# A change to a kernel

A Trainium2 kernel in Tile for eight cores. Each change is traced through the code before it is run; then its result is given, and at the end why.

## The inputs

From the reference program:

~~~python
kernel_name = 'mk_decoder_preln_d1_seqx_r4_a7534c'
~~~

The reference program's inputs, by name, type and shape, before any split over the cores:

~~~text
x: bfloat16 [16, 256, 512]
ctx_2048: bfloat16 [16, 256, 512]
mask_Bx1x2048_fk1: bfloat16 [16, 1, 512]
L0_attn_w_q: bfloat16 [512, 2048]
L0_attn_w_kv: bfloat16 [512, 1024]
L0_attn_w_dense: bfloat16 [2048, 512]
L0_xattn_Wq: bfloat16 [256, 256]
L0_xattn_bq: bfloat16 [256]
L0_xattn_Wk: bfloat16 [256, 256]
L0_xattn_bk: bfloat16 [256]
L0_xattn_Wv: bfloat16 [256, 256]
L0_xattn_bv: bfloat16 [256]
L0_ffn_Wg: bfloat16 [8, 512]
L0_ffn_W1: bfloat16 [8, 256, 512]
L0_ffn_W2: bfloat16 [8, 512, 256]
L0_ffn_W3: bfloat16 [8, 256, 512]
L0_ffn_bias: bfloat16 [8]
~~~

## The kernel

This version passes the check below.

~~~python
import concourse.bass as bass
import concourse.tile as tile
from concourse import mybir
BF = mybir.dt.bfloat16
HF = mybir.dt.float16
F32 = mybir.dt.float32
ALU = mybir.AluOpType
ACT = mybir.ActivationFunctionType
AX = mybir.AxisListType
CORES = ("core_a", "core_b", "hbm")
def input_shard_spec():
    return {
        "x": (CORES, None, None),
        "ctx_2048": (CORES, None, None),
        "mask_Bx1x2048_fk1": (CORES, None, None),
        "L0_ffn_W1": (CORES, None, None),
        "L0_ffn_W2": (CORES, None, None),
        "L0_ffn_W3": (CORES, None, None),
    }
def kernel(tc, ins, outs):
    nc = tc.nc
    out = outs[0]
    with (
        tc.sbuf_pool(name="const", bufs=1) as cp,
        tc.sbuf_pool(name="wts", bufs=1) as wtp,
        tc.sbuf_pool(name="work", bufs=2) as wp,
        tc.sbuf_pool(name="work1", bufs=1) as w1,
        tc.sbuf_pool(name="ptp", bufs=6) as ptp,
        tc.tile_pool(name="ps", bufs=2, space=bass.MemoryType.PSUM) as pp,
        tc.tile_pool(name="pss", bufs=1, space=bass.MemoryType.PSUM) as sp,
    ):
        body(tc, nc, ins, out, cp, wtp, wp, w1, ptp, pp, sp)
def body(tc, nc, ins, out, cp, wtp, wp, w1, ptp, pp, sp):
    V, A, G, PE = nc.vector, nc.scalar, nc.gpsimd, nc.tensor
    def ps(shape, dt=F32, tag="b"):
        return pp.tile(shape, dt, name="ps_" + tag, tag=tag)
    def load(q, t, src, **kw):
        q.dma_start(out=t, in_=src, **kw)
    x_sb = cp.tile([128, 4, 512], BF, name="x_sb")
    xr = ins["x"].rearrange("b (t p) h -> p (b t) h", p=128)
    wkv = wtp.tile([128, 4, 1024], BF, name="wkv", offset=16384)
    wkvr = ins["L0_attn_w_kv"].rearrange("(k p) e -> p k e", p=128)
    wq = wtp.tile([128, 4, 2048], BF, name="wq", offset=0)
    wqr = ins["L0_attn_w_q"].rearrange("(k p) e -> p k e", p=128)
    wd = cp.tile([128, 16, 512], BF, name="wd")
    wdr = ins["L0_attn_w_dense"].rearrange("(k p) e -> p k e", p=128)
    w13 = w1.tile([128, 4, 512], BF, name="w13", tag="xf")
    w2n = w1.tile([128, 4, 256], BF, name="w2n", tag="hi")
    xw = cp.tile([128, 3, 2, 256], BF, name="xw")
    ctx = cp.tile([128, 4, 512], BF, name="ctx")
    bqk = cp.tile([128, 2, 2], BF, name="bqk")
    bv = cp.tile([128, 256], BF, name="bv")
    mk = cp.tile([128, 8], BF, name="mk")
    wg = cp.tile([8, 512], BF, name="wg")
    eb = cp.tile([128, 8], BF, name="eb")
    S, Q = nc.sync, nc.gpsimd
    load(S, x_sb[:, 0:2, :], xr[:, 0:2, :])
    load(nc.scalar, bqk[:, 0, :], ins["L0_xattn_bq"].rearrange("(m p) -> p m", p=128), allow_slow_non_contiguous=True)
    load(nc.scalar, bqk[:, 1, :], ins["L0_xattn_bk"].rearrange("(m p) -> p m", p=128), allow_slow_non_contiguous=True)
    load(nc.scalar, bv[:], ins["L0_xattn_bv"][None, :].broadcast_to([128, 256]))
    load(nc.scalar, mk[:], ins["mask_Bx1x2048_fk1"].rearrange("b o (t p) -> p (b o t)", p=128), allow_slow_non_contiguous=True)
    load(nc.scalar, wg[:], ins["L0_ffn_Wg"][:, :])
    load(nc.scalar, eb[:], ins["L0_ffn_bias"][None, :].broadcast_to([128, 8]))
    load(S, wkv[:, :, 0:512], wkvr[:, :, 0:512])
    load(S, wkv[:, :, 512:1024], wkvr[:, :, 512:1024])
    for i in range(4):
        load(S, wq[:, :, i * 512:(i + 1) * 512], wqr[:, :, i * 512:(i + 1) * 512])
    for i in range(2):
        load(S, wd[:, i * 8:(i + 1) * 8, :], wdr[:, i * 8:(i + 1) * 8, :])
    load(S, ctx[:], ins["ctx_2048"].rearrange("b (t p) h -> p (b t) h", p=128))
    for i, n in enumerate(["L0_xattn_Wk", "L0_xattn_Wq", "L0_xattn_Wv"]):
        load(S, xw[:, (1, 0, 2)[i]], ins[n].rearrange("(t p) c -> p t c", p=128))
    load(S, x_sb[:, 2:4, :], xr[:, 2:4, :])
    load(S, w13[:, 0:2, :], ins["L0_ffn_W1"].rearrange("e (t p) h -> p (e t) h", p=128))
    load(S, w13[:, 2:4, :], ins["L0_ffn_W3"].rearrange("e (t p) h -> p (e t) h", p=128))
    load(S, w2n[:], ins["L0_ffn_W2"].rearrange("e (t p) h -> p (e t) h", p=128))
    identb = cp.tile([128, 128], BF, name="identb")
    identh = cp.tile([128, 128], HF, name="identh")
    for t in (identb, identh):
        V.memset(t[:], 1.0)
        G.affine_select(out=t[:], in_=t[:], pattern=[[1, 128]], compare_op=ALU.is_equal, fill=0.0, base=0, channel_multiplier=-1)
    mhalf = cp.tile([128, 2], F32, name="mhalf")
    V.memset(mhalf[:], -0.5)
    wed = nc.dram_tensor("wed", [8, 128, 3072], BF)
    def expert_prep():
        mine = w1.tile([128, 3, 1024], BF, name="mine", tag="wbc")
        for j in range(2):
            for half in range(2):
                p = ps([128, 8, 128], BF)
                for i in range(4):
                    k, f = half * 2 + i // 2, i % 2
                    PE.transpose(p[:, i, :], w13[:, j * 2 + f, k * 128:(k + 1) * 128], identb[:])
                yield 0.3
                V.tensor_copy(mine[:, j, half * 512:(half + 1) * 512], p[:, 0:4, :].rearrange("p a b -> p (a b)"))
        p = ps([128, 8, 128], BF)
        for kf in range(2):
            for ht in range(4):
                PE.transpose(p[:, kf * 4 + ht, :], w2n[:, ht, kf * 128:(kf + 1) * 128], identb[:])
        V.tensor_copy(mine[:, 2, :], p[:].rearrange("p a b -> p (a b)"))
        with tc.collective(replica_groups=[list(range(8))], shared_outs=[wed[:]], sems=1) as cc:
            (recv,) = cc.sems
            n = cc.remote_dma_broadcast_einops(wed[:], mine[:].rearrange("p a f -> p (a f)"), remote_sem=recv, repeat="R p f -> S R p f")
            cc.wait_inc(recv, n, acquire=[wed[:]])
        yield 0.5
    def load_experts():
        we = []
        for e in range(8):
            if e < 4:
                t = cp.tile([128, 3, 1024], BF, name=f"we{e}")
            else:
                t = wtp.tile([128, 3, 1024], BF, name=f"we{e}", offset=(e - 4) * 6144)
            nc.sync.dma_start(out=t[:].rearrange("p a f -> p (a f)"), in_=wed[e])
            we.append(t)
        return we
    xwT = cp.tile([128, 3, 2, 256], BF, name="xwT")
    wgT = cp.tile([128, 4, 8], HF, name="wgT")
    xk = cp.tile([128, 2, 2, 2, 512], HF, name="xk")
    xv = cp.tile([128, 2, 4, 16, 17], BF, name="xv")
    bqkf = cp.tile([128, 2, 2], F32, name="bqkf")
    mkf = cp.tile([128, 8], F32, name="mkf")
    ebf = cp.tile([128, 8], F32, name="ebf")
    eo = cp.tile([128, 2], F32, name="eo")
    kb = cp.tile([128, 2, 2], F32, name="kb")
    def cross_prep():
        V.tensor_copy(bqkf[:], bqk[:])
        V.tensor_copy(mkf[:], mk[:])
        V.tensor_copy(ebf[:], eb[:])
        oddi = cp.tile([128, 2], mybir.dt.int32, name="oddi")
        G.iota(oddi[:], pattern=[[0, 2]], base=0, channel_multiplier=1)
        V.tensor_scalar(oddi[:], oddi[:], 16, None, op0=ALU.bitwise_and)
        V.tensor_scalar(eo[:, 1:2], oddi[:, 1:2], 1.0 / 16, None, op0=ALU.mult)
        V.tensor_scalar(eo[:, 0:1], oddi[:, 0:1], -1.0 / 16, 1.0, op0=ALU.mult, op1=ALU.add)
        for par in range(2):
            V.tensor_scalar(kb[:, :, par], bqkf[:, 1, :], eo[:, par:par + 1], None, op0=ALU.mult)
        for i in range(3):
            p = ps([128, 8, 128], BF)
            for kc in range(2):
                for ot in range(2):
                    PE.transpose(p[:, kc * 2 + ot, :], xw[:, i, ot, kc * 128:(kc + 1) * 128], identb[:])
            yield 0.3
            V.tensor_copy(xwT[:, i].rearrange("p a b -> p (a b)"), p[:, 0:4, :].rearrange("p a b -> p (a b)"))
        p = ps([128, 8, 128], BF)
        for k in range(4):
            PE.transpose(p[:, k, 0:8], wg[:, k * 128:(k + 1) * 128], identb[0:8, 0:8])
        V.tensor_copy(wgT[:], p[:, 0:4, 0:8])
    def cross_kv(b):
        V.memset(xv[:, b, :, :, 16:17], 1.0)
        for m in range(2):
            p = ps([128, 512])
            for kc in range(2):
                PE.matmul(p[:], xwT[:, 1, kc, m * 128:(m + 1) * 128], ctx[:, b * 2 + kc, :], start=kc == 0, stop=kc == 1)
            yield 0.5
            for par in range(2):
                V.tensor_scalar(xk[:, b, m, par, :], p[:], eo[:, par:par + 1], kb[:, m, par:par + 1], op0=ALU.mult, op1=ALU.add)
        for st in range(4):
            p = ps([128, 512])
            for kc in range(2):
                PE.matmul(p[:, 0:256], ctx[:, b * 2 + kc, st * 128:(st + 1) * 128], xwT[:, 2, kc, :], start=kc == 0, stop=kc == 1)
            yield 0.3
            V.tensor_tensor(xv[:, b, st, :, 0:16], p[:, 0:256].rearrange("p (h d) -> p h d", d=16), bv[:].rearrange("p (h d) -> p h d", d=16), op=ALU.add)
            G.tensor_scalar(xv[:, b, st], xv[:, b, st], mkf[:, b * 4 + st:b * 4 + st + 1], None, op0=ALU.mult)
    def layernorm(src, dst):
        st6 = wp.tile([128, 2, 6], F32, name="st6")
        mv = wp.tile([128, 2, 2], F32, name="mv")
        ve = wp.tile([128, 2], F32, name="ve")
        rstd = wp.tile([128, 2], F32, name="rstd")
        for t in range(2):
            V.bn_stats(st6[:, t, :], src[:, t, :])
            V.bn_aggr(mv[:, t, :], st6[:, t, :])
        V.tensor_scalar(ve[:], mv[:, :, 1], 1e-5, None, op0=ALU.add)
        G.tensor_tensor(rstd[:], ve[:], mhalf[:], op=ALU.pow)
        for t in range(2):
            V.tensor_scalar(dst[:, t, :], src[:, t, :], mv[:, t, 0:1], rstd[:, t:t + 1], op0=ALU.subtract, op1=ALU.mult)
        return mv, rstd
    def transpose_tokens(src, dst):
        p = ps([128, 8, 128], HF)
        for k in range(4):
            for t in range(2):
                PE.transpose(p[:, k * 2 + t, :], src[:, t, k * 128:(k + 1) * 128], identh[:])
        V.tensor_copy(dst.rearrange("p k t -> p (k t)"), p[:].rearrange("p a b -> p (a b)"))
    x1 = cp.tile([128, 4, 512], F32, name="x1")
    x2 = x1
    ob = x_sb
    sa_scale = 128.0 ** -0.5
    big = cp.tile([128, 8192], HF, name="big")
    def self_attn(b):
        xn = wp.tile([128, 2, 512], HF, name="xn")
        layernorm(x_sb[:, b * 2:b * 2 + 2, :], xn)
        xnT = wp.tile([128, 4, 256], HF, name="xnT")
        transpose_tokens(xn, xnT[:])
        kT = wp.tile([128, 4, 256], HF, name="kT")
        for g2 in range(2):
            p = ps([128, 2, 256], tag="a")
            for g in range(2):
                e = (g2 * 2 + g) * 128
                for k in range(4):
                    PE.matmul(p[:, g, :], wkv[:, k, e:e + 128], xnT[:, k, :], start=k == 0, stop=k == 3)
            yield 1.0
            V.tensor_copy(kT[:, g2 * 2:g2 * 2 + 2, :], p[:])
        v = wp.tile([128, 2, 4, 129], BF, name="v")
        V.memset(v[:, :, :, 128:129], 1.0)
        for t in range(2):
            p = ps([128, 512], tag="a")
            for k in range(4):
                PE.matmul(p[:], xnT[:, k, t * 128:(t + 1) * 128], wkv[:, k, 512:1024], start=k == 0, stop=k == 3)
            yield 1.0
            A.copy(v[:, t, :, 0:128], p[:].rearrange("p (g d) -> p g d", d=128))
        cn = big[:, 0:4096].rearrange("p (t h d) -> p t h d", t=2, h=16)
        for g in range(4):
            qT = wp.tile([128, 4, 256], HF, name="qT")
            for h2 in range(2):
                p = ps([128, 2, 256], tag="a")
                for h in range(2):
                    e = (g * 4 + h2 * 2 + h) * 128
                    for k in range(4):
                        PE.matmul(p[:, h, :], wq[:, k, e:e + 128], xnT[:, k, :], start=k == 0, stop=k == 3)
                yield 1.0
                (A.copy if h2 else V.tensor_copy)(qT[:, h2 * 2:h2 * 2 + 2, :], p[:])
            P0 = wp.tile([128, 4, 256], BF, name="P0")
            P1 = wp.tile([128, 4, 128], BF, name="P1")
            for h2 in range(2):
                p = ps([128, 2, 256])
                hs = slice(h2 * 2, h2 * 2 + 2)
                PE.matmul(p[:], kT[:, g, 0:128], qT[:, hs, :], start=True, stop=True)
                A.activation(P0[:, h2 * 2:h2 * 2 + 2, :], p[:], ACT.Exp, scale=sa_scale)
            p = ps([128, 4, 128])
            PE.matmul(p[:], kT[:, g, 128:256], qT[:, :, 128:256], start=True, stop=True)
            yield 0.9
            A.activation(P1[:], p[:], ACT.Exp, scale=sa_scale)
            G.affine_select(out=P0[:, :, 0:128], in_=P0[:, :, 0:128], pattern=[[0, 4], [1, 128]], compare_op=ALU.is_ge, fill=0.0, base=0, channel_multiplier=-1)
            G.affine_select(out=P1[:], in_=P1[:], pattern=[[0, 4], [1, 128]], compare_op=ALU.is_ge, fill=0.0, base=0, channel_multiplier=-1)
            for t in range(2):
                for h2 in range(2):
                    p = ps([128, 2, 129])
                    for h in range(2):
                        hh = h2 * 2 + h
                        PE.matmul(p[:, h, :], P0[:, hh, t * 128:(t + 1) * 128], v[:, 0, g, :], start=True, stop=t == 0)
                        if t == 1:
                            PE.matmul(p[:, h, :], P1[:, hh, :], v[:, 1, g, :], start=False, stop=True)
                    yield 0.25
                    ri = wp.tile([128, 2, 1], F32, name="ri")
                    V.reciprocal(ri[:], p[:, :, 128:129])
                    V.tensor_tensor(cn[:, t, g * 4 + h2 * 2:g * 4 + h2 * 2 + 2, :], p[:, :, 0:128], ri[:].broadcast_to([128, 2, 128]), op=ALU.mult)
        cT = big[:, 4096:8192].rearrange("p (t h d) -> p t h d", t=2, h=16)
        for t in range(2):
            for hf in range(2):
                p = ps([128, 8, 128], HF)
                for i in range(8):
                    PE.transpose(p[:, i, :], cn[:, t, hf * 8 + i, :], identh[:])
                yield 0.6
                V.tensor_copy(cT[:, t, hf * 8:hf * 8 + 8, :], p[:])
        for t in range(2):
            p = ps([128, 512], tag="a")
            for k in range(16):
                PE.matmul(p[:], cT[:, t, k, :], wd[:, k, :], start=k == 0, stop=k == 15)
                if k % 4 == 3:
                    yield 1.0
            V.tensor_tensor(x1[:, b * 2 + t, :], p[:], x_sb[:, b * 2 + t, :], op=ALU.add)
    def cross_attn(b):
        xn = wp.tile([128, 2, 512], HF, name="xn")
        layernorm(x1[:, b * 2:b * 2 + 2, :], xn)
        q = w1.tile([128, 2, 512], HF, name="q")
        for m in range(2):
            p = ps([128, 512])
            for kc in range(2):
                PE.matmul(p[:], xwT[:, 0, kc, m * 128:(m + 1) * 128], xn[:, kc, :], start=kc == 0, stop=kc == 1)
            yield 0.5
            V.tensor_scalar(q[:, m, :], p[:], bqkf[:, 0, m:m + 1], None, op0=ALU.add)
        on = w1.tile([128, 4, 16, 16], HF, name="on")
        for m in range(2):
            for par in range(2):
                PT = []
                for st in range(4):
                    s = sp.tile([128, 4, 512], F32, name="s")
                    for j in range(4):
                        r = slice(j * 32, j * 32 + 32)
                        PE.matmul(s[:, j, :], xk[r, b, m, par, st * 128:(st + 1) * 128], q[r, m, :], start=True, stop=True)
                    t = ptp.tile([128, 4, 512], BF, name="PT")
                    A.activation(t[:], s[:], ACT.Exp, scale=0.25)
                    PT.append(t)
                    yield 2.0
                p = ps([128, 4, 4, 17])
                for tt in range(4):
                    for j in range(4):
                        for st in range(4):
                            PE.matmul(p[:, tt, j, :], PT[st][:, j, tt * 128:(tt + 1) * 128], xv[:, b, st, m * 8 + j * 2 + par, :], start=st == 0, stop=st == 3)
                    yield 0.4
                ri = wp.tile([128, 4, 4, 1], F32, name="rix")
                V.reciprocal(ri[:], p[:, :, :, 16:17])
                V.tensor_tensor(ri[:], ri[:], mkf[:, b * 4:b * 4 + 4, None, None].broadcast_to([128, 4, 4, 1]), op=ALU.mult)
                for tt in range(4):
                    ov = on[:, tt].rearrange("p (m j r) d -> p m j r d", m=2, j=4)[:, m, :, par, :]
                    V.tensor_tensor(ov, p[:, tt, :, 0:16], ri[:, tt].broadcast_to([128, 4, 16]), op=ALU.mult)
        for ot in range(2):
            p = ps([128, 4, 128], HF)
            for tt in range(4):
                PE.transpose(p[:, tt, :], on[:, tt, ot * 8:ot * 8 + 8, :].rearrange("p h d -> p (h d)"), identh[:])
            yield 0.3
            V.tensor_tensor(x2[:, b * 2 + ot, :], p[:].rearrange("p a b -> p (a b)"), x1[:, b * 2 + ot, :], op=ALU.add)
    def moe(b):
        xf = w1.tile([128, 2, 512], F32, name="xf")
        layernorm(x2[:, b * 2:b * 2 + 2, :], xf)
        hi = w1.tile([128, 2, 512], HF, name="hi")
        lo = w1.tile([128, 2, 512], HF, name="lo")
        A.copy(hi[:], xf[:])
        V.tensor_tensor(lo[:], xf[:], hi[:], op=ALU.subtract)
        hiT = w1.tile([128, 4, 256], HF, name="hiT")
        loT = w1.tile([128, 4, 256], HF, name="loT")
        transpose_tokens(hi, hiT[:])
        transpose_tokens(lo, loT[:])
        yield 1.0
        p = ps([128, 2, 8])
        for t in range(2):
            for i, src in enumerate((hiT, loT)):
                for k in range(4):
                    PE.matmul(p[:, t, :], src[:, k, t * 128:(t + 1) * 128], wgT[:, k, :], start=i == 0 and k == 0, stop=i == 1 and k == 3)
        yield 0.4
        r = wp.tile([128, 2, 8], F32, name="r")
        A.activation(r[:], p[:], ACT.Exp, scale=-1.0)
        V.tensor_scalar(r[:], r[:], 1.0, None, op0=ALU.add)
        V.reciprocal(r[:], r[:])
        sc = wp.tile([128, 2, 8], F32, name="sc")
        V.tensor_tensor(sc[:], r[:], ebf[:, None, :].broadcast_to([128, 2, 8]), op=ALU.add)
        mx = wp.tile([128, 2, 8], F32, name="mx")
        wsel = wp.tile([128, 2, 8], F32, name="wsel")
        den = wp.tile([128, 2], F32, name="den")
        for t in range(2):
            V.max(mx[:, t, :], sc[:, t, :])
            V.scalar_tensor_tensor(wsel[:, t, :], sc[:, t, :], mx[:, t, 1:2], r[:, t, :], op0=ALU.is_ge, op1=ALU.mult)
        V.reduce_sum(den[:], wsel[:], axis=AX.X)
        V.tensor_scalar(den[:], den[:], 2.0, None, op0=ALU.mult)
        V.reciprocal(den[:], den[:])
        wh = wp.tile([128, 2, 8], HF, name="wh")
        V.tensor_tensor(wh[:], wsel[:], den[:, :, None].broadcast_to([128, 2, 8]), op=ALU.mult)
        wbc = w1.tile([128, 8, 256], BF, name="wbc")
        for e2 in range(4):
            p = ps([128, 2, 256])
            for e in range(2):
                for t in range(2):
                    PE.matmul(p[:, e, t * 128:(t + 1) * 128], wh[:, t, e2 * 2 + e:e2 * 2 + e + 1].broadcast_to([128, 128]), identh[:], start=True, stop=True)
            yield 0.3
            A.copy(wbc[:, e2 * 2:e2 * 2 + 2, :], p[:])
        acc = [ps([128, 512], tag="a") for t in range(2)]
        for e in range(8):
            g = wp.tile([128, 2, 256], BF, name="g")
            for f in range(2):
                p = ps([128, 2, 256])
                for j in range(2):
                    for k in range(4):
                        c = k * 256 + f * 128
                        PE.matmul(p[:, j, :], we[e][:, j, c:c + 128], hiT[:, k, :], start=k == 0, stop=k == 3)
                yield 1.1
                th = wp.tile([128, 256], F32, name="th")
                A.activation(th[:], p[:, 0, :], ACT.Tanh, scale=0.5)
                u = wp.tile([128, 256], F32, name="u")
                V.scalar_tensor_tensor(u[:], th[:], 1.0, p[:, 0, :], op0=ALU.add, op1=ALU.mult)
                V.tensor_tensor(g[:, f, :], u[:], p[:, 1, :], op=ALU.mult)
            gw = wp.tile([128, 2, 256], BF, name="gw")
            V.tensor_tensor(gw[:], g[:], wbc[:, e:e + 1, :].broadcast_to([128, 2, 256]), op=ALU.mult)
            for t in range(2):
                for f in range(2):
                    PE.matmul(acc[t][:], gw[:, f, t * 128:(t + 1) * 128], we[e][:, 2, f * 512:(f + 1) * 512], start=e == 0 and f == 0, stop=e == 7 and f == 1)
            yield 1.0
        for t in range(2):
            V.tensor_tensor(ob[:, b * 2 + t, :], acc[t][:], x2[:, b * 2 + t, :], op=ALU.add)
    def drain(*gens):
        live = [[0.0, i, g] for i, g in enumerate(gens)]
        while live:
            cur = min(live)
            try:
                cur[0] += next(cur[2])
            except StopIteration:
                live.remove(cur)
    def chain(*gens):
        for g in gens:
            yield from g
    outr = out.rearrange("(r b) (t p) h -> p r (b t) h", r=8, p=128)
    drain(chain(self_attn(0), cross_prep(), cross_kv(0)))
    drain(cross_attn(0), chain(expert_prep(), self_attn(1), cross_kv(1)))
    we = load_experts()
    drain(cross_attn(1), moe(0))
    drain(moe(1))
    big_b = big[:].bitcast(BF)
    st = [wd[:].rearrange("p a f -> p (a f)").rearrange("p (r f) -> p r f", r=8), big_b.rearrange("p (r f) -> p r f", r=8)]
    with tc.collective(replica_groups=[list(range(8))], shared_outs=[wd[:], big_b], sems=2) as cc:
        for b in range(2):
            n = cc.remote_dma_broadcast_einops(st[b], ob[:, b * 2:b * 2 + 2, :].rearrange("p a f -> p (a f)"), remote_sem=cc.sems[b], repeat="R p f -> S p R f")
        for b in range(2):
            cc.wait_inc(cc.sems[b], n, acquire=[(wd[:], big_b)[b]])
            for t in range(2):
                (nc.sync, nc.scalar)[t].dma_start(out=outr[:, :, b * 2 + t, :], in_=st[b].rearrange("p r (t f) -> p r t f", t=2)[:, :, t, :])
~~~

## The check

Each version is built for the chip and then run in the instruction-level simulator with its race detector on. The run must end, and the outputs must be finite and agree with the reference within bounds. A version can fail by a data race, a semaphore race, a deadlock, NaN or inf, wrong values, a read of memory that it has not written, or a refusal by the build. The simulator fills memory that was never written with NaN and refuses most reads of bytes that still belong to an earlier tile. Tile gives a tile its slot at its first write; tiles of one tag take their slots in the order in which the code first writes them, while other ready work may be reordered; a deadlock over slots is found when the kernel is built.

## Change 1, to the kernel above

~~~diff
--- before.py
+++ after.py
@@ -26,14 +26,15 @@
         tc.sbuf_pool(name="work", bufs=2) as wp,
         tc.sbuf_pool(name="work1", bufs=1) as w1,
         tc.sbuf_pool(name="ptp", bufs=6) as ptp,
-        tc.tile_pool(name="ps", bufs=2, space=bass.MemoryType.PSUM) as pp,
+        tc.tile_pool(name="ps", bufs=3, space=bass.MemoryType.PSUM) as pp,
+        tc.tile_pool(name="psx", bufs=1, space=bass.MemoryType.PSUM) as xp,
         tc.tile_pool(name="pss", bufs=1, space=bass.MemoryType.PSUM) as sp,
     ):
-        body(tc, nc, ins, out, cp, wtp, wp, w1, ptp, pp, sp)
-def body(tc, nc, ins, out, cp, wtp, wp, w1, ptp, pp, sp):
+        body(tc, nc, ins, out, cp, wtp, wp, w1, ptp, pp, xp, sp)
+def body(tc, nc, ins, out, cp, wtp, wp, w1, ptp, pp, xp, sp):
     V, A, G, PE = nc.vector, nc.scalar, nc.gpsimd, nc.tensor
-    def ps(shape, dt=F32, tag="b"):
-        return pp.tile(shape, dt, name="ps_" + tag, tag=tag)
+    def ps(shape, dt=F32, tag="a"):
+        return (xp if tag == "x" else pp).tile(shape, dt, name="ps_" + tag, tag=tag)
     def load(q, t, src, **kw):
         q.dma_start(out=t, in_=src, **kw)
     x_sb = cp.tile([128, 4, 512], BF, name="x_sb")
@@ -218,15 +219,24 @@
                 (A.copy if h2 else V.tensor_copy)(qT[:, h2 * 2:h2 * 2 + 2, :], p[:])
             P0 = wp.tile([128, 4, 256], BF, name="P0")
             P1 = wp.tile([128, 4, 128], BF, name="P1")
-            for h2 in range(2):
-                p = ps([128, 2, 256])
-                hs = slice(h2 * 2, h2 * 2 + 2)
-                PE.matmul(p[:], kT[:, g, 0:128], qT[:, hs, :], start=True, stop=True)
-                A.activation(P0[:, h2 * 2:h2 * 2 + 2, :], p[:], ACT.Exp, scale=sa_scale)
-            p = ps([128, 4, 128])
-            PE.matmul(p[:], kT[:, g, 128:256], qT[:, :, 128:256], start=True, stop=True)
-            yield 0.9
-            A.activation(P1[:], p[:], ACT.Exp, scale=sa_scale)
+            if b == 0:
+                s = sp.tile([128, 4, 512], F32, name="s")
+                for h2 in range(2):
+                    PE.matmul(s[:, h2, :], kT[:, g, 0:128], qT[:, h2 * 2:h2 * 2 + 2, :], start=True, stop=True)
+                PE.matmul(s[:, 2, :], kT[:, g, 128:256], qT[:, :, 128:256], start=True, stop=True)
+                yield 0.8
+                A.activation(P0[:], s[:, 0:2, :], ACT.Exp, scale=sa_scale)
+                A.activation(P1[:], s[:, 2, :], ACT.Exp, scale=sa_scale)
+            else:
+                for h2 in range(2):
+                    p = ps([128, 2, 256])
+                    hs = slice(h2 * 2, h2 * 2 + 2)
+                    PE.matmul(p[:], kT[:, g, 0:128], qT[:, hs, :], start=True, stop=True)
+                    A.activation(P0[:, hs, :], p[:], ACT.Exp, scale=sa_scale)
+                p = ps([128, 4, 128])
+                PE.matmul(p[:], kT[:, g, 128:256], qT[:, :, 128:256], start=True, stop=True)
+                yield 0.8
+                A.activation(P1[:], p[:], ACT.Exp, scale=sa_scale)
             G.affine_select(out=P0[:, :, 0:128], in_=P0[:, :, 0:128], pattern=[[0, 4], [1, 128]], compare_op=ALU.is_ge, fill=0.0, base=0, channel_multiplier=-1)
             G.affine_select(out=P1[:], in_=P1[:], pattern=[[0, 4], [1, 128]], compare_op=ALU.is_ge, fill=0.0, base=0, channel_multiplier=-1)
             for t in range(2):
@@ -279,7 +289,7 @@
                     A.activation(t[:], s[:], ACT.Exp, scale=0.25)
                     PT.append(t)
                     yield 2.0
-                p = ps([128, 4, 4, 17])
+                p = ps([128, 4, 4, 17], tag="x")
                 for tt in range(4):
                     for j in range(4):
                         for st in range(4):
@@ -340,52 +350,55 @@
                     PE.matmul(p[:, e, t * 128:(t + 1) * 128], wh[:, t, e2 * 2 + e:e2 * 2 + e + 1].broadcast_to([128, 128]), identh[:], start=True, stop=True)
             yield 0.3
             A.copy(wbc[:, e2 * 2:e2 * 2 + 2, :], p[:])
-        acc = [ps([128, 512], tag="a") for t in range(2)]
-        for e in range(8):
-            g = wp.tile([128, 2, 256], BF, name="g")
-            for f in range(2):
-                p = ps([128, 2, 256])
+        hs = sp.tile([128, 4, 512], F32, name="s") if b else None
+        for t in range(2):
+            acc = ps([128, 512])
+            tok = slice(t * 128, t * 128 + 128)
+            for e in range(8):
+                p = hs[:, e % 4, :].rearrange("p (j f t) -> p j f t", j=2, f=2) if b else ps([128, 2, 2, 128])[:]
                 for j in range(2):
-                    for k in range(4):
-                        c = k * 256 + f * 128
-                        PE.matmul(p[:, j, :], we[e][:, j, c:c + 128], hiT[:, k, :], start=k == 0, stop=k == 3)
+                    for f in range(2):
+                        for k in range(4):
+                            c = k * 256 + f * 128
+                            PE.matmul(p[:, j, f, :], we[e][:, j, c:c + 128], hiT[:, k, tok], start=k == 0, stop=k == 3)
                 yield 1.1
-                th = wp.tile([128, 256], F32, name="th")
-                A.activation(th[:], p[:, 0, :], ACT.Tanh, scale=0.5)
-                u = wp.tile([128, 256], F32, name="u")
-                V.scalar_tensor_tensor(u[:], th[:], 1.0, p[:, 0, :], op0=ALU.add, op1=ALU.mult)
-                V.tensor_tensor(g[:, f, :], u[:], p[:, 1, :], op=ALU.mult)
-            gw = wp.tile([128, 2, 256], BF, name="gw")
-            V.tensor_tensor(gw[:], g[:], wbc[:, e:e + 1, :].broadcast_to([128, 2, 256]), op=ALU.mult)
-            for t in range(2):
+                th = wp.tile([128, 2, 128], F32, name="th")
+                A.activation(th[:], p[:, 0], ACT.Tanh, scale=0.5)
+                u = wp.tile([128, 2, 128], F32, name="u")
+                V.scalar_tensor_tensor(u[:], th[:], 1.0, p[:, 0], op0=ALU.add, op1=ALU.mult)
+                g = wp.tile([128, 2, 128], BF, name="g")
+                V.tensor_tensor(g[:], u[:], p[:, 1], op=ALU.mult)
+                gw = wp.tile([128, 2, 128], BF, name="gw")
+                V.tensor_tensor(gw[:], g[:], wbc[:, e:e + 1, tok].broadcast_to([128, 2, 128]), op=ALU.mult)
                 for f in range(2):
-                    PE.matmul(acc[t][:], gw[:, f, t * 128:(t + 1) * 128], we[e][:, 2, f * 512:(f + 1) * 512], start=e == 0 and f == 0, stop=e == 7 and f == 1)
-            yield 1.0
-        for t in range(2):
-            V.tensor_tensor(ob[:, b * 2 + t, :], acc[t][:], x2[:, b * 2 + t, :], op=ALU.add)
-    def drain(*gens):
+                    PE.matmul(acc[:], gw[:, f, :], we[e][:, 2, f * 512:(f + 1) * 512], start=e == 0 and f == 0, stop=e == 7 and f == 1)
+                yield 0.5
+            V.tensor_tensor(ob[:, b * 2 + t, :], acc[:], x2[:, b * 2 + t, :], op=ALU.add)
+            send(b, t)
+    outr = out.rearrange("(r b) (t p) h -> p r (b t) h", r=8, p=128)
+    def send(b, t):
+        st = (wd[:].rearrange("p a f -> p (a f)"), big[:].bitcast(BF))[b][:, t * 4096:(t + 1) * 4096]
+        with tc.collective(replica_groups=[list(range(8))], shared_outs=[st], sems=1) as cc:
+            (recv,) = cc.sems
+            n = cc.remote_dma_broadcast_einops(st.rearrange("p (r f) -> p r f", r=8), ob[:, b * 2 + t, :], remote_sem=recv, repeat="R p f -> S p R f")
+            cc.wait_inc(recv, n, acquire=[st])
+        nc.sync.dma_start(out=outr[:, :, b * 2 + t, :], in_=st.rearrange("p (r f) -> p r f", r=8))
+    def drain(*gens, rate=(1.0, 1.0)):
         live = [[0.0, i, g] for i, g in enumerate(gens)]
         while live:
             cur = min(live)
             try:
-                cur[0] += next(cur[2])
+                cur[0] += next(cur[2]) / rate[cur[1]]
             except StopIteration:
                 live.remove(cur)
     def chain(*gens):
         for g in gens:
             yield from g
     outr = out.rearrange("(r b) (t p) h -> p r (b t) h", r=8, p=128)
+    def load_moe(b):
+        if b == 0:
+            we.extend(load_experts())
+        yield from moe(b)
+    we = []
     drain(chain(self_attn(0), cross_prep(), cross_kv(0)))
-    drain(cross_attn(0), chain(expert_prep(), self_attn(1), cross_kv(1)))
-    we = load_experts()
-    drain(cross_attn(1), moe(0))
-    drain(moe(1))
-    big_b = big[:].bitcast(BF)
-    st = [wd[:].rearrange("p a f -> p (a f)").rearrange("p (r f) -> p r f", r=8), big_b.rearrange("p (r f) -> p r f", r=8)]
-    with tc.collective(replica_groups=[list(range(8))], shared_outs=[wd[:], big_b], sems=2) as cc:
-        for b in range(2):
-            n = cc.remote_dma_broadcast_einops(st[b], ob[:, b * 2:b * 2 + 2, :].rearrange("p a f -> p (a f)"), remote_sem=cc.sems[b], repeat="R p f -> S p R f")
-        for b in range(2):
-            cc.wait_inc(cc.sems[b], n, acquire=[(wd[:], big_b)[b]])
-            for t in range(2):
-                (nc.sync, nc.scalar)[t].dma_start(out=outr[:, :, b * 2 + t, :], in_=st[b].rearrange("p r (t f) -> p r t f", t=2)[:, :, t, :])
+    drain(chain(cross_attn(0), load_moe(0)), chain(expert_prep(), self_attn(1), cross_kv(1), cross_attn(1), moe(1)), rate=(1.0, 1.2))
~~~

### Trace

1. Diff by hunk.
 - Pools: `ps` goes from `bufs=2` to `bufs=3`. A new pool `psx` has `bufs=1`, and `pss` stays.
 - `ps()`: the default tag becomes "a", and tag "x" goes to `xp`.
 - `self_attn`: for b=0 the scores go to an `sp` tile of tag `s`. For b=1 they stay in `ps`, with yield 0.8.
 - `cross_attn`: the context tile `p` takes tag "x".
 - `moe`: the token tile loop is now outermost. `acc` is one tile per t, b=1 hidden values go to quarters of an `s` tile, and `g`, `th`, `u`, `gw` are re-cut.
 - `send(b, t)`: four small collectives into halves of `wd` and `big`, replacing the tail collective.
 - `drain`: it gains `rate`. `load_moe` calls `load_experts` late, and the last three drains become one drain of two long chains.

2. PSUM total. Before: tags "a" and "b" times 2 gave 4 banks, plus `s` at 4 x 2 KiB = 4 banks, so 8. After: "a" times 3 = 3, "x" = 1, `s` = 4, again 8. The widest new "x" tile is 4·4·17·4 = 1088 bytes, inside one bank. Space fits.

3. Score operands of `self_attn(0)`. `PE.matmul(s[:, h2, :], ...)` writes 512 fp32 columns, one bank each for h2 = 0, 1, with index 2 in the third bank. `A.activation(P0[:], s[:, 0:2, :], ...)` has 1024 elements on each side, shaped 4x256 against 2x512. Element order agrees: h2·512 + h·256 + token is the head order of `P0`. ScalarE may read PSUM. Whether the builder insists on equal shapes is not printed and the Trainium skill does not say, so no verdict is drawn from it.

4. Does `load_experts` still come after the last use of `wq` and `wkv`? `we4`..`we7` sit at offsets 0 to 24576 of `wts`, over `wq` (0 to 16384) and `wkv` (16384 to 24576). The trace order follows the yield costs.
 Generator 0, `cross_attn(0)`: 2·0.5 = 1.0, then four (m, par) passes of 4·2.0 + 4·0.4 = 9.6, then 2·0.3. The total is 1.0 + 38.4 + 0.6 = 40.0 at rate 1.0.
 Generator 1, `expert_prep`: 4·0.3 + 0.5 = 1.7. `self_attn(1)`: 2 + 2 + 4·(2 + 0.8 + 1.0) + 2.4 + 8 = 29.6. `cross_kv(1)`: 1.0 + 1.2 = 2.2. The running sums are 31.3 and 33.5; divided by 1.2 they are 26.08 and 27.92.
 So `we.extend(load_experts())` is traced at 40.0, after `self_attn(1)` at 26.08 and after the `cc.wait_inc` of `expert_prep`. The read of `wed[e]` and the overwrite of `wq` and `wkv` are in order. This place closes.

5. What does the merged chain start at 27.92? `cross_attn(1)`, while `cross_attn(0)` lasts until 40.0. In the old code `drain(cross_attn(0), ...)` ended before `drain(cross_attn(1), moe(0))` began, so the two never overlapped. Both use `q = w1.tile([128, 2, 512], HF, name="q")`, and `work1` has `bufs=1`; the same goes for `on`. Both also use `s = sp.tile(...)`, `bufs=1`.

6. Trace order around that point. Generator 0's third pass (m=1, par=0) starts at 1.0 + 2·9.6 = 20.2. Its four `s` tiles are traced at 20.2, 22.2, 24.2 and 26.2, and its four `tt` parts follow from 28.2 with the last yield ending at 29.8. The fourth pass (m=1, par=1) traces its four `s` tiles from 29.8 on.
 Generator 1: at 27.92, `layernorm` and the matmuls of m=0 are traced. At 28.33, the write `q[:, 0, :]` and the matmuls of m=1. At 28.75, the write `q[:, 1, :]` and the first `s` of `cross_attn(1)`. Its yield of 2.0 leads to 30.42.
 So the order of tag `s` is: twelve tiles of `cross_attn(0)`, then one of `cross_attn(1)` at 28.75, then the thirteenth of `cross_attn(0)` at 29.8.

7. Can the new `q` get its slot? Its first write is `V.tensor_scalar(q[:, m, :], p[:], bqkf[:, 0, m:m + 1], ...)` from 28.33. The only slot belongs to `cross_attn(0)`'s `q` until every reader of that tile is done. Among those readers is `PE.matmul(s[:, j, :], xk[r, b, m, par, ...], q[r, m, :], ...)` of the fourth pass, traced from 29.8. So the new `q` waits for the fourth pass.

8. Could the scheduler reorder the fourth pass ahead? Its matmuls first-write the thirteenth `s` tile of `cross_attn(0)`. Tiles of one tag are first written in code order, and `cross_attn(1)`'s first `s` comes before it. That earlier tile's first write reads `q[r, m, :]` of the new `q`. The cycle is: `q` of b=1 waits on release of `q` of b=0; that waits on the fourth pass's `s`; that waits on the `s` of b=1; that waits on `q` of b=1. No link can be served by other ready work.

9. Does a second slot remove it? `work1` is unchanged at `bufs=1`, and the diff does not rename `q`. Nothing opens the cycle, so no complete schedule exists.

10. The same shape recurs later. `moe(0)` runs from 40.0 to 40.0 + 2.6 + 16·1.6 = 68.2, while `moe(1)` would start at 73.5 / 1.2 = 61.25. `hiT` and `wbc` are also single-slot in `work1` and are read by `moe(0)` to its end. The gate tile `p` of `moe(1)`, tag "a", has its first matmul on the blocked `hiT`, and the later tag "a" tiles of `moe(0)` queue behind it. That is an independent second cycle.

11. Remaining places. In `moe(1)`, `hs[:, e % 4, :]` holds 2·2·128 = 512 fp32, one bank, and is reused after four experts under Tile's tracked dependencies. In `moe(0)`, `acc` occupies one "a" slot with two left for hidden tiles. `send` splits `wd` and `big` into two halves of 4096 columns, eight ranks times 512, which matches `ob[:, b * 2 + t, :]`. How the collective orders remote writes is not printed, so nothing is concluded there.

12. Weighing. The cycle of steps 7 and 8 follows from the fixed yield costs and single slots, so it is present on every schedule, and scheduling meets it before anything runs. The cycle of step 10 comes after it. The shape question of step 3 remains unproven. The forecast is that the build finds a slot deadlock on `q` and `s` between the two `cross_attn` generators.

Verdict before the run: it deadlocks (chance of passing: 4 in 100).

### Result

The version deadlocked.

~~~text
concourse.bass_interp.DeadlockException: Deadlock detected!
Tile q_1327 (needed by I-1348, InstTensorScalarPtr from kernel.py::278) is waiting for a slot of tag 'q' (without tag= or offset=, a tile's tag is its name) of pool 'work1' (bufs=1); all of that tag's slots are held by q_622.
If the tiles on a line above must be live at the same time, raise bufs= for their tag or give some of them another tag.
Core 0, ins I-1371, InstMatmult from kernel.py::287 deadlocked waiting for instruction I-1348, InstTensorScalarPtr from kernel.py::278 to complete in instruction I-1371
Core 0, ins I-1372, InstMatmult from kernel.py::287 deadlocked waiting for instruction I-1348, InstTensorScalarPtr from kernel.py::278 to complete in instruction I-1372
Core 0, ins I-1372, InstMatmult from kernel.py::287 deadlocked waiting for instruction I-1371, InstMatmult from kernel.py::287 to start in instruction I-1372
Core 0, ins I-1373, InstMatmult from kernel.py::287 deadlocked waiting for instruction I-1371, InstMatmult from kernel.py::287 to start in instruction I-1373
Core 0, ins I-1374, InstMatmult from kernel.py::287 deadlocked waiting for instructi
~~~

## Trying a fix

Steps 7 and 8 found this fault: q_1327, needed by I-1348 at line 278, is the new `q`; q_622 holds the only slot, and the line 287 matmuls wait behind I-1348. The rates must place `cross_attn(1)` after `cross_attn(0)`, which also clears step 10.

~~~diff
--- before.py
+++ after.py
@@ -402,3 +402,3 @@
     we = []
     drain(chain(self_attn(0), cross_prep(), cross_kv(0)))
-    drain(chain(cross_attn(0), load_moe(0)), chain(expert_prep(), self_attn(1), cross_kv(1), cross_attn(1), moe(1)), rate=(1.0, 1.2))
+    drain(chain(cross_attn(0), load_moe(0)), chain(expert_prep(), self_attn(1), cross_kv(1), cross_attn(1), moe(1)), rate=(1.25, 1.0))
~~~

`cross_attn(0)` now ends at 40.0 / 1.25 = 32.0, before `cross_attn(1)` starts at 33.5, and the expert loads still follow `self_attn(1)`, which ends at 31.3. `moe(0)` ends at 54.56, before `moe(1)` starts at 73.5. Both cycles close without more space. The four `send` collectives and the unequal shapes of `P0` and `s[:, 0:2, :]` carry the remaining risk. Chance of passing: 80 in 100.

The patched version passed the check.

The run confirms that the new rates remove the deadlock; the patched version was not run on a chip. The patch cures the fault. Where the try says "Both cycles close", read that both are removed: neither can form under these rates. The patch gives up tracing `cross_attn(1)` alongside `cross_attn(0)`, and `moe(1)` alongside `moe(0)`, but keeps `cross_attn(1)` beside `moe(0)`. Second slots for the tiles shared by overlapping calls, beginning with `q`, are another place to mend, and no run tested that.

## Why change 1 failed

The rule comes with the check: tiles of one tag are first written in code order, and a single slot must be released before the next tile takes it. Before the change, `drain(cross_attn(0), ...)` ended before `drain(cross_attn(1), moe(0))` began, and `drain(moe(1))` came last. Those separate drains protected the single-slot tiles. The new rates restore both orders inside the merged drain.

On a chip. The build stops while the instructions are being ordered, so no program exists and nothing reaches a chip.

The trace in hindsight. The forecast was right. Steps 6 to 8 decided it: the `s` order, 28.75 before 29.8, and the single `q` slot closing the cycle.

The result confirms the wait on `q`. The printed part of the message, which is cut off, does not show step 10's second cycle, so it has no confirmation of its own. The patched version does not have it: there `moe(0)` is traced to its end at 54.56, and `moe(1)` starts only at 73.5. Step 3 left the shape match of `P0[:]` and `s[:, 0:2, :]` open, and step 11 the ordering of the collectives. Both stand unchanged in the patched version, so the check accepts them.

To carry over. When a change lets two calls of one generator overlap, list the tags that both write and the slots of each, and compare the traced order of their first writes with the last reads of the tile being replaced. A cycle closes when a tile of the second call waits for a slot that the first call still holds, and the first call can release it only after a later tile whose first write comes in code order behind a tile of the same tag of the second call that depends on the waiting one. The tag of that later tile may have more than one slot, as tag "a" has in step 10.
